# A change to a kernel

A Trainium2 kernel in raw Bass. Each change is traced through the code before it is run; then its result is given, and at the end why.

## The inputs

The reference program's inputs, by name, type and shape:

~~~text
L0_attn_x: float32 [2, 1024, 128]
L0_attn_miu_x: float32 [1, 1, 128]
L0_attn_lambda_: float32 [5, 1, 1, 128]
L0_attn_A_lora: float32 [128, 160]
L0_attn_B_lora: float32 [5, 32, 128]
L0_attn_td_miu: float32 [1, 1, 128]
L0_attn_td_A: float32 [128, 64]
L0_attn_td_B: float32 [64, 128]
L0_attn_u: float32 [2, 64]
L0_attn_Wr: float32 [128, 128]
L0_attn_Wk: float32 [128, 128]
L0_attn_Wv: float32 [128, 128]
L0_attn_Wg: float32 [128, 128]
L0_attn_Wo: float32 [128, 128]
L0_attn_gn_gamma: float32 [128]
L0_attn_gn_beta: float32 [128]
L0_ffn_router_w: float32 [128, 16]
L0_ffn_w1: float32 [16, 128, 256]
L0_ffn_b1: float32 [16, 256]
L0_ffn_w2: float32 [16, 256, 128]
L0_ffn_b2: float32 [16, 128]
L0_c: float32 [2, 128]
L0_wmod: float32 [128, 768]
L1_attn_Wq: float32 [128, 512]
L1_attn_Wk: float32 [128, 512]
L1_attn_Wv: float32 [128, 512]
L1_attn_Wo: float32 [512, 128]
L1_ffn_gate_w: float32 [8, 128]
L1_ffn_w1: float32 [8, 128, 704]
L1_ffn_w2: float32 [8, 704, 128]
L1_ffn_w3: float32 [8, 128, 704]
L1_c: float32 [2, 128]
L1_wmod: float32 [128, 768]
~~~

## The kernel

This version passes the check below. Parts that the changes do not touch are left out, as marked.

~~~python
from contextlib import ExitStack
import numpy as np
import concourse.bass as bass
from concourse import mybir
F32 = mybir.dt.float32
I32 = mybir.dt.int32
U32 = mybir.dt.uint32
ALU = mybir.AluOpType
ACT = mybir.ActivationFunctionType
AX = mybir.AxisListType
P = 128
BATCH, SEQ, C = 2, 1024, 128
CHUNKS = SEQ // P
# ... lines 14 to 31 left out
GROUPS = HL_HEADS * HL_DIM // P
# ... lines 33 to 35 left out
FULL1 = F1 // P
TAIL1 = F1 - FULL1 * P
T1 = 256
# ... lines 39 to 47 left out
SLOTS1 = E1_LIVE * CAP1 + -(-NARROW1 // 2) * T1
PAY = C + 4
MAIN1 = FULL1 * P
EXPERT1 = 2 * F1 + (FULL1 + 1) * C
def shape_constants():
# ... lines 53 to 56 left out
    parts["before"] = (row < col)
    parts["ones"] = np.ones((P, P))
    parts["head2"] = (row // RW_DIM == col // RW_DIM)
    parts["causal"] = np.concatenate([row <= col, row < col, row <= col], axis=1)
# ... lines 61 to 67 left out
    parts["leaf"] = np.concatenate(leaf, axis=1)
# ... lines 69 to 81 left out
    return at, np.concatenate([np.asarray(a, np.float32) for a in parts.values()], axis=1)
CONST_AT, _ = shape_constants()
CONST_COLS = max(b for _, b in CONST_AT.values())
def bass_adaln_stack(nc, t, out):
    ctx = ExitStack()
    with ctx:
# ... lines 88 to 104 left out
        pair = ctx.enter_context(nc.psum_tensor("pair", [P, 1024], F32))
# ... lines 106 to 113 left out
        t["moe1_out"] = nc.dram_tensor("moe1_out", (2 * BATCH * SEQ + T1, C), F32, kind="Internal").ap()
# ... lines 115 to 136 left out
        halves = [pair[:, 0:512], pair[:, 512:1024]]
# ... lines 138 to 142 left out
        with nc.sbuf_tensor("hT_all", [P, TILES, P], F32) as hT_all:
            with nc.cleanup_on_exit():
                expert_phase(nc, t, const, bank + halves, cst, wall, s_wall, h_all, ends0, s_sent0, mx0,
# ... lines 146 to 166 left out
def rwkv_phase(nc, t, const, x_sb, x_bc, eps_pow, mod_col, mod_row, bank, pair, cst, W0T, mv, rstd, W1, s_w1, s_w2,
               sbw_all, h_all, blank, s_fill, router, s_router, gate, s_gate1, wall, s_wall, mx, oh, idf, ends,
               slot, s_sent):
    with ExitStack() as ctx:
# ... lines 171 to 298 left out
        def halves(a, m):
            return a[:, :].rearrange("p (k h e) -> p k h e", h=2, e=1 << m)
# ... lines 301 to 306 left out
        def _(sp):
# ... lines 308 to 331 left out
            sp.dma_start(staged[:, :, F1:F1 + TAIL1], w1[:, :, MAIN1:F1]).then_inc(s_w2, 16)
            sp.dma_start(staged[:, :, F1 + TAIL1:2 * F1], w1[:, :, 0:MAIN1]).then_inc(s_w2, 16)
            for e in range(E1_LIVE):
                sp.dma_start(t["moe1_w"][e, :, 2 * F1:2 * F1 + MAIN1].rearrange("p (f n) -> p f n", f=FULL1),
                             t["moe_w2"][e, 0:MAIN1, :].rearrange("(f p) n -> p f n", p=P)).then_inc(s_w2, 16)
            sp.dma_start(staged[0:TAIL1, :, 2 * F1 + MAIN1:],
                         t["moe_w2"][:, MAIN1:F1, :].rearrange("e p n -> p e n")).then_inc(s_w2, 16)
            sp.dma_start(staged[TAIL1:P, :, 2 * F1 + MAIN1:],
                         blank[TAIL1:P, 0:1, 0:C].to_broadcast([P - TAIL1, E1_LIVE, C])).then_inc(s_w2, 16)
# ... lines 341 to 344 left out
            for k in range(2):
                sp.dma_start(slots[k], blank[:, k:k + 1, :].to_broadcast([P, SLOTS1 // T1, PAY])).then_inc(s_fill, 16)
# ... lines 347 to 360 left out
        def _(dve):
# ... lines 362 to 556 left out
            def step(i, q, prepare, tail):
# ... lines 558 to 563 left out
                for m in lv:
# ... lines 565 to 570 left out
                    dve.tensor_tensor(halves(rl[m + 1], m)[:, :, 1], halves(rl[m], m)[:, :, 1],
# ... lines 572 to 635 left out
        def _(pool):
# ... lines 637 to 699 left out
            def send(tiles):
                for n in tiles:
                    c = n % BATCH * CHUNKS + n // BATCH
                    pool.indirect_dma_start(out=t["moe0_slots"], out_offset=bass.IndirectOffsetOnAxis(
                        ap=slot[:, c:c + 1], axis=0), in_=h_all[:, c, :], in_offset=None).then_inc(s_sent, 16)
            def step(i, q, prepare, tail):
                kl, tot = kls[q], tots[q]
                start(pool, i)
                for m in lv:
# ... lines 709 to 712 left out
                    pool.tensor_tensor(halves(kl[m + 1], m)[:, :, 0], halves(kl[m], m)[:, :, 0],
# ... lines 714 to 752 left out
        def _(act):
# ... lines 754 to 777 left out
            def doubled(n, q, src, dst, plain):
                a, d = halves(src[q][0], 0), halves(dst, 0)
# ... lines 780 to 826 left out
            def step(i, q, prepare, tail):
                rl, kl = rls[q], kls[q]
                start(act, i)
                for m in lv:
# ... lines 831 to 834 left out
                    act.activation(halves(rl[m + 1], m)[:, :, 0], halves(rl[m], m)[:, :, 0],
                                   ACT.Copy).then_inc(s_rc, 1)
                    act.activation(halves(kl[m + 1], m)[:, :, 1], halves(kl[m], m)[:, :, 1],
# ... lines 838 to 873 left out
        def _(pe):
# ... lines 875 to 994 left out
            def ranks(k):
                out, first, count, wide = blocks(k)
                pe.wait_ge(s_roh, k + 1)
                pe.matmul(out[:, 0:count * E0], cst("before"), oh[:, first:first + count, :].rearrange("p c e -> p (c e)"),
# ... lines 999 to 1115 left out
def gather_results(pool, t, yt, slot, c, s_back):
    for b in range(BATCH):
        n = b * CHUNKS + c
        pool.indirect_dma_start(out=yt[:, n, :], out_offset=None, in_=t["moe0_slots"],
                                in_offset=bass.IndirectOffsetOnAxis(ap=slot[:, n:n + 1], axis=0)).then_inc(s_back[c], 16)
def expert_phase(nc, t, const, bank, cst, wall, s_wall, h_all, ends, s_sent, mx, gate,
                 gate_rows, s_gate, yt, weight, slot, s_back):
    with ExitStack() as ctx:
# ... lines 1124 to 1127 left out
        ALL = E0 + EXTRA0
        DEPTH = len(bank)
# ... lines 1130 to 1138 left out
        hid = [sb(f"e_hid{k}", [P, 2, P]) for k in range(DEPTH)]
        yg = sb("e_yg", [P, ALL, C])
# ... lines 1141 to 1155 left out
        def _(sp):
# ... lines 1157 to 1161 left out
            def store(a, b):
                sp.wait_ge(e_y, b)
                sp.dma_start(rows[:, a:b, :], yg[:, a:b, :]).then_inc(s_out, 16)
# ... lines 1165 to 1179 left out
        def _(act):
# ... lines 1181 to 1184 left out
            for n in range(ALL):
                act.wait_ge(e_up, n + 1)
                for f in range(2):
                    act.activation(hid[n % DEPTH][:, f, :], bank[n % DEPTH][:, f * P:(f + 1) * P], ACT.Gelu,
                                   bias=weights(n)[:, 2 * F0 + f:2 * F0 + f + 1]).then_inc(e_gelu, 1)
        @block.vector
        def _(dve):
# ... lines 1192 to 1208 left out
            def results(n):
                dve.wait_ge(e_down, n + 1)
                dve.tensor_copy(yg[:, n, :], down(n % DEPTH)).then_inc(e_y, 1)
# ... lines 1212 to 1217 left out
        def _(pe):
# ... lines 1219 to 1245 left out
            def down_product(n):
                pe.wait_ge(e_gelu, 2 * n + 2)
                for f in range(2):
                    pe.matmul(down(n % DEPTH), hid[n % DEPTH][:, f, :], weights(n)[:, F0 + f * P:F0 + (f + 1) * P],
# ... lines 1250 to 1262 left out
def layer1_phase(nc, t, const, x_sb, x_bc, eps_pow, sbw, mod_col, mod_row, quad, bank, pair, cst, hT_all, W, s_w1, s_w2,
                 s_fill, gate_rows, yt, weight, slot0, s_back, wall, h_all, out):
    with ExitStack() as ctx:
# ... lines 1266 to 1269 left out
        PER = BATCH * GROUPS
        UNITS = CHUNKS * PER
        LAST = UNITS - PER
# ... lines 1273 to 1275 left out
        qk = [sb(f"h_qk{k}", [P, 2, P]) for k in range(PER)]
        vt = [sb(f"h_vt{k}", [P, P]) for k in range(PER)]
        kqt = [sb(f"h_kqt{k}", [P, 2, P]) for k in range(PER)]
        kg = [sb(f"h_kg{k}", [P, 2, P]) for k in range(PER)]
        masked = [sb(f"h_masked{k}", [P, HPG, 3 * P]) for k in range(4)]
        aT = [sb(f"h_aT{k}", [P, P]) for k in range(PER)]
        gT = [sb(f"h_gT{k}", [P, P]) for k in range(PER)]
        oT = [sb(f"h_oT{k}", [P, P]) for k in range(PER)]
        states = [sb(f"h_state{k}", [P, 3 * D]) for k in range(PER)]
# ... lines 1285 to 1358 left out
        F = range(FULL1 + 1)
# ... lines 1360 to 1362 left out
        xT = [sb(f"f_xT{k}", [P, T1]) for k in range(2)]
        xT_last = sb("f_xT_last", [P, T1])
        sa = [sb(f"f_sa{k}", [P, T1]) for k in range(3)]
        hid = [sb(f"f_hid{k}", [P, FULL1 + 1, T1]) for k in range(2)]
        token_of = [sb(f"f_token{k}", [P, 2], U32) for k in range(2)]
        yg = [sb(f"f_y{k}", [P, 2, C]) for k in range(2)]
# ... lines 1369 to 1372 left out
        turned = pair[:, 0:T1]
# ... lines 1374 to 1376 left out
        f_turn, f_xT, f_up, f_sa, f_hid = sem("f_s_turn"), sem("f_s_xT"), sem("f_s_up"), sem("f_s_sa"), sem("f_s_hid")
        f_down, f_y, f_tok, f_cw = sem("f_s_down"), sem("f_s_y"), sem("f_s_tok"), sem("f_s_cw")
# ... lines 1379 to 1382 left out
        def unit(i, k, d):
            return i + (k + d) // PER, (k + d) % PER
        def live(i, k, d, last=UNITS):
            return not isinstance(i, int) or 0 <= i * PER + k + d < last
        def upto(n, most):
            return min(n, most) if isinstance(n, int) else n
        def filled(i, k):
            return upto(i * PER + k + 2, UNITS + 3)
        def steps(eng, step):
            step(0, -2)
            step(0, -1)
            for i in range(2):
                for k in range(PER):
                    step(i, k)
            for n in range(0, CHUNKS - 3):
                for k in range(PER):
                    step(n + 2, k)
            for k in range(PER + 3):
                step(CHUNKS - 1, k)
        USUAL = {"stats": 3, "normalise": 4, "logits": 5, "top2": 6, "rank": 7, "slots": PER}
        def routed(i, k, part):
            for m in (i - 2, i - 1, i):
                if 0 <= m < ROUTED1 and (i - 1 - m) * PER + k == USUAL[part]:
# ... lines 1406 to 1411 left out
        def block_of(n, f):
            return n * len(F) + f
        def halves(n):
            return 1 if EARLY1 <= n < EARLY1 + 2 * NARROW1 and (n - EARLY1) % 2 else 2
        def before(n):
            return sum(halves(m) for m in range(n))
        def sent(q, n):
            return 16 * sum(halves(m) for m in range(n) if m % 2 == q)
        def entry(n):
            m = n - EARLY1
            return WIDE1 + m // 2 if halves(n) == 1 else m // 2 if m < 2 * NARROW1 else m - NARROW1
        def up_bank(n, f):
            return quad[:, block_of(n, f) % 4, :]
# ... lines 1425 to 1430 left out
        COUNT = (CHUNKS - 1, PER + 1)
        LATE = 3
        @block.tensor
        def _(pe):
# ... lines 1435 to 1450 left out
            def project(i, k):
                now = i * PER + k
# ... lines 1453 to 1467 left out
            def token_major(i, k):
                now = i * PER + k
                pe.wait_ge(s_kqt, upto((now + 2) * 2, UNITS * 2 + 2))
                pe.wait_ge(s_ng, upto(now + 2, UNITS + 3))
                if k % GROUPS == 3 and live(i, k, -4):
                    pe.wait_ge(s_outc, i * BATCH + (k - 3) // GROUPS)
                last = None
                if live(i, k, 1):
# ... lines 1476 to 1479 left out
                if live(i, k, -1):
# ... lines 1481 to 1483 left out
                if k % GROUPS == 2 and live(i, k, -3):
# ... lines 1485 to 1491 left out
            def products(i, k):
                now = i * PER + k
                pe.wait_ge(s_mask, now + 2)
                last = None
                if live(i, k, 1):
# ... lines 1497 to 1501 left out
                if live(i, k, -1):
# ... lines 1503 to 1509 left out
            def from_states(i, k):
                now = i * PER + k
# ... lines 1512 to 1520 left out
                for part in range(2):
                    if live(i, k, 0):
# ... lines 1523 to 1527 left out
                    if live(i, k, -2):
# ... lines 1529 to 1533 left out
            def rank(m):
# ... lines 1535 to 1537 left out
                pe.matmul(ranks, cst("before"), ohs[:, :, :].rearrange("p b e -> p (b e)"), start=True, stop=False)
                pe.matmul(ranks, cst("ones"), cum[:, :, :].rearrange("p b e -> p (b e)"), start=False,
                          stop=True).then_inc(r_rank, 1)
            def from_chunk(i, k):
                new, old = masked[(k - 1) % 4], masked[(k - 3) % 4]
                if live(i, k, 0):
# ... lines 1544 to 1551 left out
                if live(i, k, -2):
# ... lines 1553 to 1560 left out
                if live(i, k, -2, LAST):
# ... lines 1562 to 1571 left out
            def step(i, k):
                if (i, k) == (CHUNKS - 1, PER):
                    turn(0)
                if (i, k) == (CHUNKS - 1, PER + 1):
# ... lines 1576 to 1578 left out
                if (i, k) == (CHUNKS - 1, PER + 2):
                    up(0, 2)
                    up(0, 3)
                if live(i, k, 2):
                    project(i, k)
                if live(i, k, 1) or live(i, k, -1) or live(i, k, -3):
                    token_major(i, k)
                m = routed(i, k, "rank")
                if m is not None:
                    pe.wait_ge(s_ac, i * PER + k + 1)
# ... lines 1589 to 1594 left out
                if live(i, k, 1) or live(i, k, -1) or live(i, k, -2):
                    products(i, k)
                if live(i, k, 0) or live(i, k, -2):
                    from_states(i, k)
                    from_chunk(i, k)
            def turn(n):
# ... lines 1601 to 1605 left out
                for k in range(halves(n)):
# ... lines 1607 to 1609 left out
            def up(n, f):
                w, s = wt[n % NB], halves(n) * P
# ... lines 1612 to 1614 left out
                if block_of(n, f) >= 4:
                    pe.wait_ge(f_hid, block_of(n, f) - 3)
                if f < FULL1:
                    pe.matmul(up_bank(n, f)[:, 0:s], w[:, F1 + TAIL1 + f * P:F1 + TAIL1 + (f + 1) * P],
                              x_of(n)[:, 0:s], start=True, stop=True)
                    pe.matmul(up_bank(n, f)[:, T1:T1 + s], w[:, f * P:(f + 1) * P], x_of(n)[:, 0:s], start=True,
                              stop=True).then_inc(f_up, 1)
                else:
                    pe.matmul(up_bank(n, f)[:, 0:s], w[:, MAIN1:F1 + TAIL1], x_of(n)[:, 0:s], start=True,
                              stop=True).then_inc(f_up, 1)
            def down(n):
                w = wt[n % NB]
                pe.wait_ge(f_hid, block_of(n + 1, 0))
                if n == 0:
                    pe.wait_ge(f_blank, 2)
                for k in range(halves(n)):
                    if n:
                        pe.wait_ge(f_y, before(n - 1) + min(k + 1, halves(n - 1)))
                    cols = slice(k * P, (k + 1) * P)
                    for f in range(FULL1):
                        pe.matmul(acc[k], hid[n % 2][:, f, cols], w[:, 2 * F1 + f * C:2 * F1 + (f + 1) * C],
                                  start=(f == 0), stop=False)
                    pe.matmul(acc[k], hid[n % 2][:, FULL1, cols], w[:, 2 * F1 + MAIN1:], start=False,
                              stop=True).then_inc(f_down, 1)
            steps(pe, step)
            pe.wait_ge(s_tab, 1)
            pe.wait_ge(s_oc, UNITS + 3)
            pe.wait_ge(r_place, (ROUTED1 - 1) * 2 + 1)
            for n in range(NT):
                if n:
                    up(n, 0)
                    up(n, 1)
                    down(n - 1)
                    up(n, 2)
                    up(n, 3)
                if n < TILES1:
                    turn(n + 1)
                up(n, 4)
                up(n, 5)
            down(NT - 1)
        @block.scalar
        def _(act):
            act.sem_inc(s_x, BATCH)
            def enter(c, b):
                act.wait_ge(p_turn, c * BATCH + b + 1)
                act.activation(hT_all[:, b * CHUNKS + c, :], entering(c, b), ACT.Identity, bias=mod_col[:, 1, 0, b:b + 1],
                               scale=mod_col[:, 1, 1, b:b + 1]).then_inc(p_hT, 1)
            for b in range(BATCH):
                enter(0, b)
            def step(i, k):
                now = i * PER + k
                if (i, k) == (CHUNKS - 1, PER):
                    turn(0)
                if (i, k) == (CHUNKS - 1, PER + 2):
                    act.activation(warm[:, :], cst("ones")[:, 0:1], ACT.Silu)
                    silu(0, 0)
                    silu(0, 1)
                if live(i, k, 2):
                    q = unit(i, k, 2)[1]
                    act.wait_ge(s_proj, now + 3)
                    act.activation(qk[q][:, :, :], proj[:, 0:2 * P].rearrange("p (k n) -> p k n", k=2),
                                   ACT.Copy).then_inc(s_qkv, 1)
                    act.activation(vt[q][:, :], proj[:, 2 * P:3 * P], ACT.Copy,
                                   scale=cst("decay_inv")[:, 0:1]).then_inc(s_qkv, 1)
                    if enters(i, k):
                        enter(*enters(i, k))
                if live(i, k, 1):
                    q = unit(i, k, 1)[1]
                    act.wait_ge(s_tok, filled(i, k))
                    act.activation(kqt[q][:, :, :], token[:, 0:2 * P].rearrange("p (k n) -> p k n", k=2), ACT.Copy,
                                   scale=GAMMA ** P).then_inc(s_kqt, 1)
                    act.activation(kg[q][:, 0, :], token[:, 0:P], ACT.Copy,
                                   scale=cst("decay_inv")[:, 0:1]).then_inc(s_kqt, 1)
                if live(i, k, -1):
                    q = unit(i, k, -1)[1]
                    act.wait_ge(s_tok, filled(i, k))
                    act.activation(kg[q][:, 1, :], token[:, 2 * P:3 * P], ACT.Copy, scale=-1.0).then_inc(s_ng, 1)
                if k % GROUPS == 2 and live(i, k, -3):
                    m, q = unit(i, k, -3)
                    b = q // GROUPS
                    act.wait_ge(s_tok, filled(i, k))
                    act.wait_ge(s_x, m * BATCH + (b + 1))
                    act.activation(added[b][:, :], token[:, 3 * P:4 * P], ACT.Copy,
                                   scale=cst("decay_out")[:, 0:1]).then_inc(s_outc, 1)
                if live(i, k, 0):
                    act.wait_ge(s_left, now + 1)
                    act.activation(gT[k][:, :], left[:, 0:P], ACT.Copy).then_inc(s_gc, 1)
                if live(i, k, -2):
                    q = unit(i, k, -2)[1]
                    act.wait_ge(s_right, now - 1)
                    act.activation(oT[q][:, :], right[:, 0:P], ACT.Copy).then_inc(s_oc, 1)
                m = routed(i, k, "rank")
                if m is not None:
                    weigh(m)
            def weigh(m):
                act.wait_ge(r_gap, m + 1)
                act.activation(eg[:, :], gap[:, :], ACT.Exp).then_inc(r_eg, 1)
            def turn(n):
                act.wait_ge(f_turn, n + 1)
                act.activation(x_of(n)[:, 0:halves(n) * P], turned[:, 0:halves(n) * P], ACT.Copy).then_inc(f_xT, 1)
            def silu(n, f):
                g, s = block_of(n, f), halves(n) * P
                act.wait_ge(f_up, g + 1)
                if g >= 3:
                    act.wait_ge(f_hid, g - 2)
                if f < FULL1:
                    act.activation(sa[g % 3][:, 0:s], up_bank(n, f)[:, 0:s], ACT.Silu).then_inc(f_sa, 1)
                else:
                    act.activation(sa[g % 3][0:TAIL1, 0:s], up_bank(n, f)[TAIL1:P, 0:s], ACT.Silu).then_inc(f_sa, 1)
            steps(act, step)
            for n in range(NT):
                for f in F:
                    if n or f > 1:
                        silu(n, f)
                    if f == 3 and n < TILES1:
                        turn(n + 1)
                if n == LATE:
                    weigh(CHUNKS - 1)
        @block.vector
        def _(dve):
            def join(c):
                dve.wait_ge(s_back[c], 16 * BATCH)
                for b in range(BATCH):
                    dve.scalar_tensor_tensor(out=yt_bc[:, b, c, :], in0=yt_bc[:, b, c, :],
                                             scalar=weight[:, b * CHUNKS + c:b * CHUNKS + c + 1],
                                             in1=mod_row[:, 0, 1, b, :], op0=ALU.mult, op1=ALU.mult).then_inc(p_scaled, 1)
                dve.wait_ge(p_scaled, c * BATCH + BATCH)
                dve.tensor_tensor(x_bc[:, :, c, :], x_bc[:, :, c, :], yt_bc[:, :, c, :], ALU.add).then_inc(p_added, 1)
                dve.wait_ge(p_added, c + 1)
                for b in range(BATCH):
                    dve.bn_stats(pst[:, b, :], x_bc[:, b, c, :]).then_inc(p_st, 1)
                dve.wait_ge(p_st, c * 4 + 2)
                for b in range(BATCH):
                    dve.bn_aggr(pmv[:, b, :], pst[:, b, :]).then_inc(p_st, 1)
            def centred(c):
                dve.wait_ge(p_rstd, c * 2 + 2)
                if c:
                    dve.wait_ge(p_turn, c * BATCH)
                for b in range(BATCH):
                    dve.tensor_scalar(pxn[:, b, :], x_bc[:, b, c, :], pmv[:, b, 0:1], prstd[:, b:b + 1], ALU.subtract,
                                      ALU.mult).then_inc(p_xn, 1)
            join(0)
            for k in range(PER):
                dve.memset(states[k][:, :], 0.0).then_inc(s_zero, 1)
            for q in range(2):
                dve.memset(hid[q][TAIL1:P, FULL1, :], 0.0).then_inc(f_blank, 1)
            dve.memset(lg[:, :, :], -3.0e38).then_inc(s_zero, 1)
            dve.memset(full[:, :], -1.0).then_inc(s_zero, 1)
            dve.tensor_copy(cum[:, 0, :], cst("base4")).then_inc(s_zero, 1)
            dve.wait_ge(s_zero, PER + 3)
            dve.sem_inc(s_st, PER)
            centred(0)
            def stats(m):
                dve.wait_ge(s_x, m * BATCH + 2 * BATCH)
# ... lines 1769 to 1804 left out
                dve.tensor_tensor(oh[:, :, :, :],
                                  cst("iota16")[:, None, None, 0:E].to_broadcast([P, BATCH, 2, E]),
                                  idf[:, :, :, None].to_broadcast([P, BATCH, 2, E]), ALU.is_equal).then_inc(r_oh, 1)
                dve.wait_ge(r_oh, m + 1)
                if not count:
                    return
                dve.tensor_tensor(ohs[:, :, :], oh[:, :, 0, :], oh[:, :, 1, :], ALU.add).then_inc(r_ohs, 1)
                dve.wait_ge(r_ohs, m + 1)
                dve.tensor_tensor(cum[:, 1, :], cum[:, 0, :], ohs[:, 0, :], ALU.add).then_inc(r_cum, 1)
            def ranked(m):
                dve.wait_ge(r_rank, m + 1)
                if m == EARLY_CHUNK:
                    dve.scalar_tensor_tensor(out=full[:, 0:E], in0=cst("iota16")[0:1, 0:E], scalar=-float(CAP1),
                                             in1=ranks[0:1, 0:E], op0=ALU.mult, op1=ALU.add).then_inc(s_full, 1)
                dve.tensor_tensor(place[:, :, :, :], oh[:, :, :, :],
                                  ranks.rearrange("p (b e) -> p b e", b=BATCH)[:, :, None, :]
                                  .to_broadcast([P, BATCH, 2, E]), ALU.mult).then_inc(r_place, 1)
            def slots(m):
                dve.wait_ge(r_place, m * 2 + 1)
                dve.tensor_reduce(place_of[:, :], place[:, :, :, :].rearrange("p b k e -> p (b k) e"), AX.X,
                                  ALU.add).then_inc(r_place, 1)
                dve.tensor_tensor(cum[:, 0, :], cum[:, 1, :], ohs[:, 1, :], ALU.add).then_inc(r_cum, 1)
                dve.wait_ge(r_place, m * 2 + 2)
                if m >= 2:
                    dve.wait_ge(r_sent[m % 2], m // 2 * 64)
                dve.tensor_copy(slots_of[m % 2][:, :], place_of[:, :]).then_inc(r_slot, 1)
            def weights(m):
                pay = pays[m % 2]
                dve.wait_ge(r_eg, m + 1)
                dve.tensor_scalar(den[:, :], eg[:, :], 1.0, None, ALU.add).then_inc(r_cw, 1)
                dve.wait_ge(r_cw, m * 3 + 1)
                dve.reciprocal(pay[:, :, 0, C + 1], den[:, :]).then_inc(r_cw, 1)
                dve.wait_ge(r_cw, m * 3 + 2)
                dve.tensor_tensor(pay[:, :, 1, C + 1], eg[:, :], pay[:, :, 0, C + 1], ALU.mult).then_inc(r_cw, 1)
            def step(i, k):
                now = i * PER + k
                if live(i, k, -1):
                    q = unit(i, k, -1)[1]
                    dve.wait_ge(s_left, now)
                    dve.wait_ge(s_gc, now + 1)
                    dve.tensor_tensor(aT[q][:, :], left[:, P:2 * P], cst("decay_row"), ALU.mult).then_inc(s_ac, 1)
                if live(i, k, -3):
                    dve.wait_ge(s_right, now - 2)
                    dve.wait_ge(s_oc, now + 1)
                m = routed(i, k, "slots")
                if m is not None:
                    ranked(m)
                if live(i, k, -3, LAST):
                    q = unit(i, k, -3)[1]
                    dve.scalar_tensor_tensor(out=states[q][:, :], in0=states[q][:, :], scalar=GAMMA ** P,
                                             in1=right[:, P:P + 3 * D], op0=ALU.mult, op1=ALU.add).then_inc(s_st, 1)
                if m is not None:
                    slots(m)
                    weights(m)
                if m == EARLY_CHUNK:
                    early_table()
                for name, part in (("stats", stats), ("normalise", normalise), ("logits", logits), ("top2", top2)):
                    m = routed(i, k, name)
                    if m is not None:
                        part(m)
                a = 0 if live(i, k, 1) else 2
                z = 3 if live(i, k, -1) else 2
                if live(i, k, 1) or live(i, k, -1):
                    dve.wait_ge(s_row, now + 2)
                    dve.tensor_tensor(masked[k % 4][:, :, a * P:z * P], quad[:, :, a * P:z * P],
                                      cst("causal")[:, None, a * P:z * P].to_broadcast([P, HPG, (z - a) * P]),
                                      ALU.mult).then_inc(s_mask, 1)
                if 0 <= i < CHUNKS - 1 and k == 1:
                    join(i + 1)
                if 0 <= i < CHUNKS - 1 and k == 2:
                    centred(i + 1)
                if (i, k) == COUNT:
                    dve.wait_ge(s_cnt, 1)
                    dve.tensor_scalar(cnt_i[:, :], left[0:1, 3 * P:3 * P + E], float(P - 1), None, ALU.add)\
                        .then_inc(s_tab, 1)
            def early_table():
                dve.wait_ge(s_full, 1)
                dve.max(full_mx[:, :], full[:, :]).then_inc(s_full, 1)
                dve.wait_ge(s_full, 2)
                dve.max_index(full_idx[:, :], full_mx[:, :], full[:, :]).then_inc(s_full, 1)
                dve.wait_ge(s_full, 3)
                dve.tensor_copy(full_e[:, :], full_idx[:, 0:1]).then_inc(s_full, 1)
                dve.wait_ge(s_full, 4)
                dve.tensor_scalar(full_base[:, :], full_e[:, :], float(CAP1), None, ALU.mult).then_inc(s_full, 1)
                dve.tensor_tensor(full_oh[:, :], cst("iota16")[0:1, 0:E], full_e[:, 0:1].to_broadcast([1, E]),
                                  ALU.is_equal).then_inc(s_full, 1)
                dve.tensor_copy(full_expert[:, :], full_e[:, :]).then_inc(s_early, 1)
                dve.wait_ge(s_full, 5)
                dve.scalar_tensor_tensor(out=full_row[:, :], in0=cst("iota16")[0:1, 0:EARLY1], scalar=float(T1),
                                         in1=full_base[:, 0:1].to_broadcast([1, EARLY1]), op0=ALU.mult, op1=ALU.add)\
                    .then_inc(s_early, 1)
            def table():
                wide, narrow = slice(0, WIDE1), slice(WIDE1, TABLE1)
                UNIT = CAP1 // P
                dve.memset(taken[:, 0:1], 0.0).then_inc(s_tab, 1)
                dve.memset(used[:, E:E + 1], 0.0).then_inc(s_tab, 1)
                dve.wait_ge(s_tab, 1)
                dve.tensor_scalar(cnt_i[:, :], cnt_i[:, :], 7, None, ALU.logical_shift_right).then_inc(s_tab, 1)
                dve.wait_ge(s_tab, 4)
                dve.tensor_scalar(pairs_i[:, :], cnt_i[:, :], 1, None, ALU.logical_shift_right).then_inc(s_tab, 1)
                dve.tensor_copy(ends[:, :], cnt_i[:, :]).then_inc(s_tab, 1)
                dve.wait_ge(s_tab, 5)
                dve.tensor_copy(pair_ends[:, :], pairs_i[:, :]).then_inc(s_tab, 1)
                dve.wait_ge(s_tab, 6)
                dve.scalar_tensor_tensor(out=nunit[:, :], in0=cst("iota16")[0:1, 0:E], scalar=-float(UNIT),
                                         in1=ends[:, :], op0=ALU.mult, op1=ALU.add).then_inc(s_tab, 1)
                dve.wait_ge(s_tab, 7)
                dve.scalar_tensor_tensor(out=npair[:, :], in0=cst("iota16")[0:1, 0:E], scalar=-float(UNIT // 2),
                                         in1=pair_ends[:, :], op0=ALU.mult, op1=ALU.add).then_inc(s_tab, 1)
                dve.wait_ge(s_full, 6)
                dve.wait_ge(s_tab, 9)
                dve.scalar_tensor_tensor(out=npair[:, :], in0=full_oh[:, :], scalar=-float(EARLY1), in1=npair[:, :],
                                         op0=ALU.mult, op1=ALU.add).then_inc(s_full, 1)
                dve.scalar_tensor_tensor(out=nunit[:, :], in0=full_oh[:, :], scalar=-2.0 * EARLY1, in1=nunit[:, :],
                                         op0=ALU.mult, op1=ALU.add).then_inc(s_full, 1)
                dve.wait_ge(s_full, 8)
# ... lines 1921 to 1930 left out
                                         op1=ALU.subtract).then_inc(s_tab, 1)
                dve.wait_ge(s_tab, 13)
                dve.tensor_tensor_scan(ends[:, :], cst("ones")[0:1, 0:E], rest[:, :], 0.0, ALU.mult,
                                       ALU.add).then_inc(s_tab, 1)
                dve.wait_ge(s_tab, 15)
                for part, of, size in ((wide, pair_ends, WIDE1), (narrow, ends, NARROW1)):
                    dve.tensor_tensor(le[:, part, :], of[:, None, :].to_broadcast([1, size, E]),
                                      cst("iota_tile")[0:1, part, None].to_broadcast([1, size, E]),
                                      ALU.is_le).then_inc(s_tab, 1)
                dve.wait_ge(s_tab, 17)
                dve.tensor_reduce(te[:, :], le[:, :, :], AX.X, ALU.add).then_inc(s_tab, 1)
                dve.tensor_tensor(ln[:, wide, :], le[:, wide, :], npair[:, None, :].to_broadcast([1, WIDE1, E]),
                                  ALU.mult).then_inc(s_tab, 1)
                dve.tensor_tensor(ln[:, narrow, :], le[:, narrow, :], step_of[:, None, :].to_broadcast([1, NARROW1, E]),
                                  ALU.mult).then_inc(s_tab, 1)
                dve.wait_ge(s_tab, 20)
                dve.tensor_reduce(bt[:, :], ln[:, :, :], AX.X, ALU.add).then_inc(s_tab, 1)
                dve.tensor_scalar(expert_of[:, :], te[:, :], float(E - 1), None, ALU.min).then_inc(s_tab, 1)
                dve.tensor_tensor(here[:, :], te[:, :], full_e[:, 0:1].to_broadcast([1, TABLE1]), ALU.is_equal)\
                    .then_inc(s_full, 1)
                dve.wait_ge(s_tab, 22)
                dve.scalar_tensor_tensor(out=rt[:, wide], in0=te[:, wide], scalar=float(UNIT // 2), in1=bt[:, wide],
                                         op0=ALU.mult, op1=ALU.subtract).then_inc(s_tab, 1)
                dve.scalar_tensor_tensor(out=rt[:, narrow], in0=te[:, narrow], scalar=float(UNIT), in1=bt[:, narrow],
                                         op0=ALU.mult, op1=ALU.add).then_inc(s_tab, 1)
                dve.wait_ge(s_tab, 24)
                dve.tensor_tensor(rt[:, :], rt[:, :], cst("iota_tile")[0:1, :], ALU.add).then_inc(s_tab, 1)
                dve.wait_ge(s_tab, 25)
                dve.wait_ge(s_full, 9)
                for part, size in ((wide, float(EARLY1)), (narrow, 2.0 * EARLY1)):
                    dve.scalar_tensor_tensor(out=rt[:, part], in0=here[:, part], scalar=size, in1=rt[:, part],
                                             op0=ALU.mult, op1=ALU.add).then_inc(s_full, 1)
                dve.wait_ge(s_full, 11)
                dve.scalar_tensor_tensor(out=rt[:, narrow], in0=used[:, 0:1].to_broadcast([1, NARROW1]), scalar=2.0,
                                         in1=rt[:, narrow], op0=ALU.mult, op1=ALU.add).then_inc(s_tab, 1)
                dve.wait_ge(s_tab, 26)
                dve.tensor_scalar(row_of[:, wide], rt[:, wide], float(T1), None, ALU.mult).then_inc(s_tab, 1)
                dve.wait_ge(s_tab, 27)
                dve.tensor_scalar(row_of[:, narrow], rt[:, narrow], float(P), None, ALU.mult).then_inc(s_table, 1)
            steps(dve, step)
            z = CHUNKS - 1
            table()
            def gate_in(n, f):
                g, s = block_of(n, f), halves(n) * P
                dve.wait_ge(f_sa, g + 1)
                if f == 0 and n >= 2:
                    dve.wait_ge(f_down, before(n - 1))
                if f < FULL1:
                    dve.tensor_tensor(hid[n % 2][:, f, 0:s], sa[g % 3][:, 0:s], up_bank(n, f)[:, T1:T1 + s], ALU.mult)\
                        .then_inc(f_hid, 1)
                else:
                    dve.tensor_tensor(hid[n % 2][0:TAIL1, f, 0:s], sa[g % 3][0:TAIL1, 0:s], up_bank(n, f)[0:TAIL1, 0:s],
                                      ALU.mult).then_inc(f_hid, 1)
            def result(n):
                for k in range(halves(n)):
                    dve.wait_ge(f_down, before(n) + k + 1)
                    if n < TILES1:
                        if k == 0 and n >= 2:
                            dve.wait_ge(f_sent[n % 2], sent(n % 2, n))
                        dve.tensor_scalar(yg[n % 2][:, k, :], acc[k], xg[n % NB][:, k, C + 1:C + 2], None, ALU.mult)\
                            .then_inc(f_y, 1)
                    elif n == TILES1:
                        dve.tensor_scalar(y_last[:, k, :], acc[k], cw[:, k, 0:1], None, ALU.mult).then_inc(f_y, 1)
                    else:
                        e = n - TILES1
                        dve.wait_ge(f_y, before(n - 1) + k + 1)
                        dve.scalar_tensor_tensor(out=y_last[:, k, :], in0=acc[k], scalar=cw[:, k, e:e + 1],
                                                 in1=y_last[:, k, :], op0=ALU.mult, op1=ALU.add).then_inc(f_y, 1)
            def last_weights():
                pay = pays[z % 2]
                weights(z)
                dve.wait_ge(r_cw, z * 3 + 3)
                for b in range(BATCH):
                    dve.tensor_scalar(cw[:, b, :], oh[:, b, 0, :], pay[:, b, 0, C + 1:C + 2], None, ALU.mult)\
                        .then_inc(f_cw, 1)
                dve.wait_ge(f_cw, BATCH)
                for b in range(BATCH):
                    dve.scalar_tensor_tensor(out=cw[:, b, :], in0=oh[:, b, 1, :], scalar=pay[:, b, 1, C + 1:C + 2],
                                             in1=cw[:, b, :], op0=ALU.mult, op1=ALU.add).then_inc(f_cw, 1)
                dve.wait_ge(f_cw, 2 * BATCH)
            for n in range(NT):
                gate_in(n, 0)
                gate_in(n, 1)
                if n:
                    result(n - 1)
                for f in range(2, FULL1 + 1):
                    gate_in(n, f)
                if n == 0:
                    stats(z)
                if n == 1:
                    normalise(z)
                if n == LATE - 1:
                    logits(z)
                    top2(z, False)
                if n == LATE + 1:
                    last_weights()
            result(NT - 1)
            for b in range(BATCH):
                dve.wait_ge(f_y, before(NT - 1) + b + 1)
                dve.tensor_tensor(y_last[:, b, :], y_last[:, b, :], mod_row[:, 1, 1, b, :], ALU.mult).then_inc(f_last, 1)
            for b in range(BATCH):
                dve.wait_ge(f_last, b + 1)
                dve.tensor_tensor(x_sb[:, b * CHUNKS + z, :], x_sb[:, b * CHUNKS + z, :], y_last[:, b, :], ALU.add)\
                    .then_inc(f_last, 1)
        @block.gpsimd
        def _(pool):
            def spread(c):
                pool.wait_ge(p_st, c * 4 + 4)
                pool.tensor_scalar(prstd[:, :], pmv[:, :, 1], LN_EPS, None, ALU.add).then_inc(p_rstd, 1)
                pool.wait_ge(p_rstd, c * 2 + 1)
                pool.tensor_tensor(prstd[:, :], prstd[:, :], eps_pow[:, 0:BATCH], ALU.pow).then_inc(p_rstd, 1)
            def add(i, b):
                n = i * BATCH + (b + 1)
                pool.wait_ge(s_outc, n)
                pool.tensor_tensor(added[b][:, :], added[b][:, :], mod_row[:, 1, 0, b, :], ALU.mult)\
                    .then_inc(s_gated, 1)
                pool.wait_ge(s_gated, n)
                pool.tensor_tensor(x_bc[:, b, bass.ds(i, 1), :], x_bc[:, b, bass.ds(i, 1), :], added[b][:, None, :],
                                   ALU.add).then_inc(s_x, 1)
            def deviation(m):
                pool.wait_ge(r_st, m * 4 + 4)
                pool.nop(nofuse=True)
                pool.tensor_scalar(nrstd[:, :], nmv[:, :, 1], LN_EPS, None, ALU.add).then_inc(r_rstd, 1)
                pool.wait_ge(r_rstd, m * 2 + 1)
# ... lines 2055 to 2071 left out
            def send(m, b, k):
                pay, slot = pays[m % 2], slots_of[m % 2]
                pool.indirect_dma_start(out=t["moe1_slots"], out_offset=bass.IndirectOffsetOnAxis(
                    ap=slot[:, b * 2 + k:b * 2 + k + 1], axis=0), in_=pay[:, b, k, :], in_offset=None)\
# ... lines 2076 to 2086 left out
            def behind(i, k):
                pool.wait_ge(s_right, i * PER + k - 1)
            def gather(c, b):
                n = b * CHUNKS + c
                pool.indirect_dma_start(out=yt[:, n, :], out_offset=None, in_=t["moe0_slots"],
                                        in_offset=bass.IndirectOffsetOnAxis(ap=slot0[:, n:n + 1], axis=0))\
# ... lines 2093 to 2106 left out
                    gather(i + 2, 0)
                if first >= 1:
                    deviation(i - 1)
                if first >= 2:
                    behind(i, 3)
                    send(i - 2, 1, 0)
                if first >= 1:
                    products(i - 1)
                    payload(i - 1)
                if i + 2 < CHUNKS:
                    behind(i, 5)
                    gather(i + 2, 1)
                if last:
                    send(i - 2, 1, 1)
                add(i, 0)
                if last:
                    ready(i - 1)
                    for b in range(BATCH):
                        for k in range(2):
                            send(i - 1, b, k)
                elif first >= 2:
                    behind(i, 6)
                    send(i - 2, 1, 1)
            chunk(0, 0)
            chunk(1, 1)
            for n in range(0, CHUNKS - 3):
                chunk(n + 2)
            z = CHUNKS - 1
            chunk(z, 2, True)
            add(z, 1)
            def tokens(n):
                pool.wait_ge(f_x[n % NB], n // NB * 16 + 16)
                if n >= 1:
                    pool.wait_ge(f_sent[(n - 1) % 2], sent((n - 1) % 2, n))
                pool.tensor_copy(token_of[n % 2][:, 0:halves(n)], xg[n % NB][:, 0:halves(n), C]).then_inc(f_tok, 1)
            def scatter(n):
                pool.wait_ge(f_tok, n + 1)
                for k in range(halves(n)):
                    pool.wait_ge(f_y, before(n) + k + 1)
                    pool.indirect_dma_start(out=t["moe1_out"], out_offset=bass.IndirectOffsetOnAxis(
                        ap=token_of[n % 2][:, k:k + 1], axis=0), in_=yg[n % 2][:, k, :], in_offset=None)\
                        .then_inc(f_sent[n % 2], 16)
            for n in range(TILES1):
                tokens(n)
                scatter(n)
                if n == 0:
                    deviation(z)
                if n == 1:
                    products(z)
            for b in range(BATCH):
                part = slice(b * CHUNKS, b * CHUNKS + ROUTED1)
                pool.wait_ge(f_back[b], 16)
                pool.tensor_tensor(back[b][:, :, 0, :], back[b][:, :, 0, :], back[b][:, :, 1, :], ALU.add)\
                    .then_inc(f_sum, 1)
                pool.wait_ge(f_sum, b * 3 + 1)
                pool.tensor_tensor(back[b][:, :, 0, :], back[b][:, :, 0, :],
                                   mod_row[:, 1, 1, b:b + 1, :].to_broadcast([P, ROUTED1, C]), ALU.mult).then_inc(f_sum, 1)
                pool.wait_ge(f_sum, b * 3 + 2)
                pool.tensor_tensor(x_sb[:, part, :], x_sb[:, part, :], back[b][:, :, 0, :], ALU.add).then_inc(f_sum, 1)
        @block.sync
        def _(sp):
            sp.wait_ge(s_w2, 16 * (5 + E1_LIVE))
            sp.wait_ge(s_early, 2)
            def weights(n):
                if n < EARLY1:
                    e = sp.value_load(full_expert[0:1, 0:1], min_val=0, max_val=E - 1)
                elif n < TILES1:
                    e = sp.value_load(expert_of[0:1, entry(n):entry(n) + 1], min_val=0, max_val=E - 1)
                else:
                    e = n - TILES1
                if n >= NB:
                    sp.wait_ge(f_down, before(n - NB + 1))
                sp.dma_start(wt[n % NB][:, :], t["moe1_w"][bass.ds(e, 1), :, :].rearrange("e p n -> p (e n)"))\
                    .then_inc(f_w[n % NB], 16)
            def load(n):
                s = halves(n)
                rows, at = (full_row, n) if n < EARLY1 else (row_of, entry(n))
                row = sp.value_load(rows[0:1, at:at + 1], min_val=0, max_val=SLOTS1 - s * P)
                if n >= NB:
                    sp.wait_ge(f_y, before(n - NB + 1))
                    sp.wait_ge(f_tok, n - NB + 1)
# ... lines 2188 to 2216 left out
def kernel(**inputs):
# ... lines 2218 to 2226 left out
    host = {
        "const": shape_constants()[1],
        "L0_attn_x": a["L0_attn_x"],
        "c_cols": np.stack([a["L0_c"].T, a["L1_c"].T], axis=1),
# ... lines 2231 to 2244 left out
    host["experts0"] = np.concatenate([w1, w2.reshape(E0, 2, P, C).transpose(0, 2, 1, 3).reshape(E0, P, 2 * C),
                                       b1.reshape(E0, 2, P).transpose(0, 2, 1), a["L0_ffn_b2"][:, :, None]], axis=2)
# ... lines 2247 to 2264 left out
~~~

## The check

Each version is built for the chip and then run in the instruction-level simulator with its race detector on. The run must end, and the outputs must be finite and agree with the reference within bounds. A version can fail by a data race, a semaphore race, a deadlock, NaN or inf, wrong values, a read of memory that it has not written, or a refusal by the build. The simulator fills memory that was never written with NaN and refuses most reads of bytes that still belong to an earlier tile. The race detector takes semaphore waits and drains, with what follows from them, as order. Queue order serves between TensorE's matmuls and transposes, except in the row-tile case below; on another engine it does not order a compute instruction's write after an earlier compute instruction's read, whatever the distance. It also counts as data races, when nothing orders them, two engines on one PSUM bank and 32-partition quadrant, reads included; two matmuls from different row tiles of one tiling mode into one bank and quadrant; and two Pool instructions in which different Q7 cores both read or both write the same 16 partitions, the cores being counted from each operand's start partition. A wait on an engine's compute instruction covers its earlier compute instructions. Most reads of SBUF or PSUM bytes last written under another tensor's name are refused, padding included.

## Change 1, to the kernel above

~~~diff
--- before.py
+++ after.py
@@ -2144,7 +2144,7 @@
                 for k in range(halves(n)):
                     pool.wait_ge(f_y, before(n) + k + 1)
                     pool.indirect_dma_start(out=t["moe1_out"], out_offset=bass.IndirectOffsetOnAxis(
-                        ap=token_of[n % 2][:, k:k + 1], axis=0), in_=yg[n % 2][:, k, :], in_offset=None)\
+                        ap=token_of[n % 2][:, k:k + 1], axis=0), in_=yg[n % 2][:, k, :], in_offset=None, compute_op=ALU.add)\
                         .then_inc(f_sent[n % 2], 16)
             for n in range(TILES1):
                 tokens(n)
~~~

### Trace

1. The diff has one hunk. In `scatter(n)` on the Pool queue, the indirect DMA from `yg[n % 2][:, k, :]` into `t["moe1_out"]` gains `compute_op=ALU.add`. It touches the DRAM tensor `moe1_out`, read through `token_of[n % 2][:, k:k + 1]`, and still increments `f_sent[n % 2]` by 16. No shape, index, count or wait changes.

2. Is the operand legal? The transfer is issued from `pool`, so it is software-generated. The Trainium skill's DMA page ties accumulate during a DMA to that path, and it names an indirect scatter with accumulate-add as an existing form. Source and destination are both F32, so no cast is added. The source is SBUF `[P, C]` and the destination is `(2 * BATCH * SEQ + T1, C)` = 4352 rows of 128. A refusal by the build does not follow from the printed lines.

3. Do the semaphores change? For n = 0, `tokens(0)` waits `f_x[0]` for 16. The scatter then waits `f_tok` for 1, and waits `f_y` for 1 at k = 0 and 2 at k = 1 if `halves(0)` is 2. Two DMAs then raise `f_sent[0]` to 32. `tokens(1)` waits `f_sent[0]` for `sent(0, 1)` = 16 * 2 = 32, and for a narrow tile both the count and the number of loop trips drop to one half. The last tile, n = TILES1 - 1, follows the same formula. The increments per DMA are unchanged, so no new deadlock arises here.

4. Are two accumulates to one row unordered? The scatters of tile n - 1 are fully waited by `tokens(n)` before tile n's token copy, and `scatter(n)` waits `f_tok` for n + 1. Scatters of different tiles are therefore ordered through completed DMAs. This matters because the accumulate is now a read followed by a write.

5. Inside one wide tile, the k = 0 and k = 1 DMAs have no mutual wait on `f_sent`. Their order rests on distinct destination rows. There are 4096 rows for 2048 tokens times two choices, one per payload, plus T1 = 256 spare rows. The fill copies `blank[:, k:k + 1, :]` for each k, which suggests separate spare rows for the two halves, but the lines that write token numbers into `blank` and `pays` are left out. If the rows are distinct, the accumulates of the two halves do not touch the same bytes. Nothing printed shows a collision.

6. What does the accumulate read on its first visit to a row? The tensor is created by `nc.dram_tensor("moe1_out", (2 * BATCH * SEQ + T1, C), F32, kind="Internal")`, so it is no input and starts with no host data. The printed fills from `blank` go to `slots[k]`, with width PAY = C + 4 = 132, and to `staged`. Neither is `moe1_out`, whose rows are C = 128 wide. The only printed writer of `moe1_out` is this scatter. An initialising write, if any, would have to stand in an unprinted line, and the former plain scatter needed none.

7. By hand: at n = 0, k = 0, partition p has token row r. Before the change, row r becomes `yg[0][p, 0, :]`. After it, row r becomes old(r) + `yg[0][p, 0, :]`. Row r has not been written, so old(r) is the simulator's NaN fill, and the sum is NaN in all 128 columns. A middle tile visits other real rows for the first time, with the same result. The last tile also does so for its real rows, while spare rows reached again carry NaN forward.

8. Does that NaN get used? Pool waits `f_back[b]`, adds `back[b][:, :, 0, :]` and `back[b][:, :, 1, :]`, multiplies by `mod_row`, and adds into `x_sb[:, part, :]`. The loads into `back` are in lines left out. Their shape, two results per token over ROUTED1 chunks, matches what the scatter stores. The NaN then passes through add, multiply and add, none of which masks it, and `x_sb` carries the result towards the output. Only the final chunk, handled in `y_last`, avoids this path.

9. Might the failure instead be classed as a refused read of unwritten memory? The stated refusals concern bytes belonging to an earlier tile or another tensor's name. Fresh Internal DRAM has no such owner, and unwritten memory is filled with NaN, so NaN in the data is the more direct form.

10. Weighing: the NaN arises at the first scatter on every schedule, while the overlap of step 5 is merely possible. The remaining doubt is an unseen clearing of `moe1_out`, with which each real row would receive one addend and the result would be correct. The forecast is NaN.

Verdict before the run: it produces NaN or inf (chance of passing: 9 in 100).

### Result

The version produced NaN or inf.

~~~text
NonfiniteError: moe1_out has 229376 nan elements, 100%
~~~

## Trying a fix

Step 6 found this fault: nothing clears `moe1_out` before the first accumulate. The 229376 elements equal 128 * 7 * 2 * 128, likely one `back[b]` load with `ROUTED1` = 7, and 100% are NaN. The repair zeroes all 4352 rows from `yg[0]` before `result(0)` writes it.

~~~diff
--- before.py
+++ after.py
@@ -1377,4 +1377,5 @@
         f_turn, f_xT, f_up, f_sa, f_hid = sem("f_s_turn"), sem("f_s_xT"), sem("f_s_up"), sem("f_s_sa"), sem("f_s_hid")
         f_down, f_y, f_tok, f_cw = sem("f_s_down"), sem("f_s_y"), sem("f_s_tok"), sem("f_s_cw")
+        f_clear = sem("f_s_clear")
         f_sent = [sem(f"f_s_sent{k}") for k in range(2)]
         f_back = [sem(f"f_s_back{b}") for b in range(BATCH)]
@@ -1759,4 +1760,5 @@
             for q in range(2):
                 dve.memset(hid[q][TAIL1:P, FULL1, :], 0.0).then_inc(f_blank, 1)
+            dve.memset(yg[0][:, 0:1, :], 0.0).then_inc(f_blank, 1)
             dve.memset(lg[:, :, :], -3.0e38).then_inc(s_zero, 1)
             dve.memset(full[:, :], -1.0).then_inc(s_zero, 1)
@@ -1983,4 +1985,6 @@
                                       ALU.mult).then_inc(f_hid, 1)
             def result(n):
+                if n == 0:
+                    dve.wait_ge(f_clear, 16)
                 for k in range(halves(n)):
                     dve.wait_ge(f_down, before(n) + k + 1)
@@ -2167,4 +2171,7 @@
         def _(sp):
             sp.wait_ge(s_w2, 16 * (5 + E1_LIVE))
+            sp.wait_ge(f_blank, 3)
+            sp.dma_start(t["moe1_out"].rearrange("(n p) c -> p n c", p=P),
+                         yg[0][:, 0:1, :].to_broadcast([P, 2 * BATCH * CHUNKS + T1 // P, C])).then_inc(f_clear, 16)
             sp.wait_ge(s_early, 2)
             def weights(n):
~~~

The clear covers 34 blocks of 128 rows. `result(0)` waits for `f_clear` at 16 before raising `f_y`, so every scatter follows the clear and `yg[0]` is not overwritten while read. The third `f_blank` increment follows the two that PE counts. The new risks are one more semaphore and real rows visited twice, which a plain scatter would have hidden. Both look unlikely. Chance of passing: 80 in 100.

The patched version passed the check.

The pass confirms that zeroing `moe1_out` before the first accumulate cures the fault and keeps `compute_op=ALU.add`; the patched version was not run on a chip. The wait in `result(0)` gives up the freedom to write `yg[0]` before the clear has landed. The tries' reading of the count as one `back[b]` load rests on left-out lines. That no row's old result is added twice is supported only by the outputs agreeing.

## Why change 1 failed

An accumulating DMA reads its destination and writes the sum later, as the Trainium skill's DMA page says; the NaN fill comes from the check. Before the change the plain scatter overwrote each row without reading it, so the missing initial value did no harm. A chip would be harmed too: it would add to whatever the Internal DRAM held, so the results would be wrong unless that happened to be zero (not run).

The trace in hindsight. The forecast was right. Steps 6 and 7 decided it, and they hold. Step 5's distinct rows rested on left-out lines, step 8 on the unprinted loads into `back`, and step 6 on no unseen initialising write. The failing run settles the last of these, since every element counted is NaN, and it settles step 9 in favour of NaN over a refused read. Step 9 listed the check's grounds too narrowly, though: the check also names a read of memory that the version has not written as a failure of its own. The message names `moe1_out` itself, before the additions that step 8 follows. The patched version passes with both halves accumulating and no added wait between them, so the check finds no race there; that agrees with step 5, though the lines that set the rows stay unseen.

To carry over. When a plain DMA write is turned into an accumulating one, find who initialises every destination row whose sum is used, and what orders that write before the first accumulate; a row of an Internal DRAM tensor has no valid old value until something has written it.
